# A change to a kernel

A Trainium2 kernel in raw Bass. Each change is traced through the code before it is run; then its result is given, and at the end why.

## The inputs

The reference program's inputs, by name, type and shape:

~~~text
r_dense_features: float32 [2048, 128]
ids: int32 [2048, 26]
tbl_0: float32 [125000, 128]
tbl_1: float32 [12500, 128]
tbl_2: float32 [1000, 128]
tbl_3: float32 [1250, 128]
tbl_4: float32 [1000, 128]
tbl_5: float32 [1000, 128]
tbl_6: float32 [1000, 128]
tbl_7: float32 [12500, 128]
tbl_8: float32 [1250, 128]
tbl_9: float32 [12500, 128]
tbl_10: float32 [1000, 128]
tbl_11: float32 [12500, 128]
tbl_12: float32 [1250, 128]
tbl_13: float32 [1250, 128]
tbl_14: float32 [12500, 128]
tbl_15: float32 [1250, 128]
tbl_16: float32 [1250, 128]
tbl_17: float32 [1250, 128]
tbl_18: float32 [1250, 128]
tbl_19: float32 [12500, 128]
tbl_20: float32 [12500, 128]
tbl_21: float32 [12500, 128]
tbl_22: float32 [1250, 128]
tbl_23: float32 [1000, 128]
tbl_24: float32 [1000, 128]
tbl_25: float32 [1000, 128]
W_top1: float32 [607, 512]
b_top1: float32 [512]
W_top2: float32 [512, 256]
b_top2: float32 [256]
W_top3: float32 [256, 1]
~~~

## The kernel

This version passes the check below. Parts that the changes do not touch are left out, as marked.

~~~python
import concourse.bass as bass
from concourse import mybir
from contextlib import ExitStack
BATCH = 2048
P = 128
NUM_TABLES = 26
F = NUM_TABLES + 1
FM = F - 1
PAIRS = F * FM // 2
LOOKED_UP = (4, 5, 6, 10, 23, 24)
GATHERED = tuple(f for f in range(NUM_TABLES) if f not in LOOKED_UP)
ORDER = (0,) + tuple(1 + f for f in GATHERED + LOOKED_UP)
X = len(LOOKED_UP)
NG = len(GATHERED)
ROWS = 1000
KT = 8
KP = ROWS // KT
B = 32
TILES = 4
GROUPS = BATCH // (P * TILES)
# ... lines 21 to 27 stand in the diff
NB = NG // TB
QB = 4
GB = QUADS // QB
ZC = [(c, min(P, PAIRS - c)) for c in range(0, PAIRS, P)]
# ... lines 32 to 42 stand in the diff
                identity_c, row_numbers_c, out):
    f32 = mybir.dt.float32
    f32r = mybir.dt.float32r
    i32 = mybir.dt.int32
    ALU = mybir.AluOpType
    RELU = mybir.ActivationFunctionType.Relu
    ctx = ExitStack()
    with ctx:
        def sb(name, shape, dt=f32):
            return ctx.enter_context(nc.sbuf_tensor(name, shape, dt))
        def bank(name):
            return ctx.enter_context(nc.psum_tensor(name, [P, 512], f32))
        def sem(name):
            return ctx.enter_context(nc.semaphore(name))
# ... lines 57 to 74 stand in the diff
        w2_sb = sb("w2_sb", [P, H1C, H2])
        w3_sb = sb("w3_sb", [P, H2C])
        b1_sb = sb("b1_sb", [P, H1C])
        b2_sb = sb("b2_sb", [P, H2C])
        y_sb = h2_t[0:1, 0, :]
        w1_dense2 = pairs_t[:, 2, :]
        staged = [h1_t[0:KP, 0:2, :].rearrange("p c n -> p (c n)"),
                  h1_t[0:KP, 2:4, :].rearrange("p c n -> p (c n)"),
                  pairs_t[0:KP, 0:2, :].rearrange("p c n -> p (c n)")]
        STAGED = len(staged)
        transpose_banks = [bank(f"transpose_bank{i}") for i in range(2)]
        lookup_banks = [bank(f"lookup_bank{i}") for i in range(2)]
        dots_banks = [bank(f"dots_bank{i}") for i in range(2)]
        layer_banks = [bank(f"layer_bank{i}") for i in range(2)]
        identity_loaded = sem("identity_loaded")
        numbers_loaded = sem("numbers_loaded")
        weights_loaded = sem("weights_loaded")
        table_staged = [sem(f"table_staged{s}") for s in range(STAGED)]
        hi_made = sem("hi_made")
        lo_made = sem("lo_made")
        memory_cleared = sem("memory_cleared")
        dense_weights_summed = sem("dense_weights_summed")
        indices_loaded = [sem(f"indices_loaded{t}") for t in range(TILES)]
        ids_loaded = [sem(f"ids_loaded{h}") for h in range(2)]
        dense_loaded = sem("dense_loaded")
        gathers_begun = sem("gathers_begun")
        gathered = [[sem(f"gathered{s}_{b}") for b in range(NB)] for s in range(2)]
        onehot_made = sem("onehot_made")
        looked_up = sem("looked_up")
        lookup_stored = sem("lookup_stored")
        transposed = sem("transposed")
        transposed_stored = sem("transposed_stored")
        dense_stored = sem("dense_stored")
        dots_done = sem("dots_done")
        dots_stored_act = sem("dots_stored_act")
        dots_stored_dve = sem("dots_stored_dve")
        dots_turned = sem("dots_turned")
        pairs_packed = sem("pairs_packed")
        pairs_transposed = sem("pairs_transposed")
        pairs_t_stored = sem("pairs_t_stored")
        layer_done = sem("layer_done")
        layer_stored = sem("layer_stored")
        out_stored = sem("out_stored")
        def looked_up_before(g, t, k=0):
# ... lines 119 to 124 stand in the diff
        LAST = (GROUPS - 1, TILES - 1)
        block = ctx.enter_context(nc.Block())
        @block.sync
        def _(sp):
            def load_indices(g, t):
                tile = g * TILES + t
                if counts(tile - 3):
# ... lines 132 to 141 stand in the diff
                before = looked_up_before(g, t)
                made = before if h else before - len(CHUNKS[(t + 1) % 2]) + HALF
                if counts(made):
# ... lines 145 to 151 stand in the diff
                load_ids(g, t, 0)
                load_ids(g, t, 1)
            def stage_table(x):
                s = x % STAGED
                if x >= STAGED:
                    sp.wait_ge(lo_made, x - STAGED + 1)
                full = KP // 16 * 16
                src = looked_up_tables[x].rearrange("(p k) d -> p (k d)", k=KT)
                sp.dma_start(staged[s][0:full, :], src[0:full, :]).then_inc(table_staged[s], 16)
                sp.dma_start(staged[s][full:KP, :], src[full:KP, :]).then_inc(table_staged[s], 16)
            load_indices(0, 0)
            stage_table(0)
            load_ids(0, 0, 0)
# ... lines 165 to 171 stand in the diff
            stage_table(4)
            load_indices(0, 1)
            stage_table(5)
            load_ids(0, 1, 0)
            sp.dma_start(w1_sb[:, 0, :], w1[0:P, :]).then_inc(weights_loaded, 16)
            sp.dma_start(w1_dense2, w1[P:2 * P, :]).then_inc(weights_loaded, 16)
            for c, (at, n) in enumerate(ZC):
                sp.dma_start(w1_sb[0:n, 1 + c, :], w1[2 * P + at:2 * P + at + n, :]).then_inc(weights_loaded, 16)
            sp.dma_start(w2_sb[:], w2.rearrange("(c p) n -> p c n", p=P)).then_inc(weights_loaded, 16)
            sp.dma_start(w3_sb[:], w3).then_inc(weights_loaded, 16)
            sp.dma_start(b1_sb[:], b1).then_inc(weights_loaded, 16)
            sp.dma_start(b2_sb[:], b2).then_inc(weights_loaded, 16)
            load_indices(0, 2)
# ... lines 185 to 196 stand in the diff
            def gather_tile(g, t):
                tile = g * TILES + t
                pool.wait_ge(indices_loaded[t], (g + 1) * 16)
                if counts(tile - 1):
                    pool.wait_ge(transposed, (tile - 1) * NB)
                pool.sem_inc(gathers_begun, 1)
                for n, f in enumerate(GATHERED):
                    nc.gpsimd.indirect_dma_start(
                        rows[:, t % 2, n, :], None, gathered_tables[n],
                        bass.IndirectOffsetOnAxis(indices[:, t, f:f + 1], 0)
                    ).then_inc(gathered[t % 2][n // TB], 16)
            for t in range(TILES):
                gather_tile(0, t)
            with pool.Fori(1, GROUPS) as g:
                for t in range(TILES):
                    gather_tile(g, t)
        @block.tensor
        def _(pe):
            def transpose_pairs(g, t, stored, bank=0):
                tile = g * TILES + t
                pe.wait_ge(pairs_packed, tile + 1)
                pe.wait_ge(transposed_stored, stored)
                for c, (at, n) in enumerate(ZC):
                    last = nc.tensor.transpose(transpose_banks[bank][0:n, c * P:(c + 1) * P],
                                               pairs[:, at:at + n], identity[:])
                last.then_inc(pairs_transposed, 1)
            def transpose_features(g, t, b):
                tile = g * TILES + t
                if b == 0:
                    if counts(tile):
                        pe.wait_ge(transposed_stored, tile * NB)
                elif b == 1:
                    if counts(tile - 1):
                        pe.wait_ge(pairs_t_stored, tile - 1)
                else:
                    pe.wait_ge(transposed_stored, tile * NB + b - 1)
                pe.wait_ge(gathered[t % 2][b], (g * 2 + t // 2 + 1) * 16 * TB)
                into = transpose_banks[(b + 1) % 2]
                for i in range(TB):
# ... lines 236 to 244 stand in the diff
            def look_up(g, t, k):
                x = CHUNKS[t % 2][k]
                before = looked_up_before(g, t, k)
                pe.wait_ge(onehot_made, before + 1)
                if counts(before - 1):
                    pe.wait_ge(lookup_stored, before - 1)
# ... lines 251 to 257 stand in the diff
                last.then_inc(looked_up, 1)
# ... lines 259 to 265 stand in the diff
                        pe.wait_ge(dots_stored_act, tile * GB + i - 1)
                        pe.wait_ge(dots_stored_dve, tile * GB + i - 1)
                    for b in range(QB):
                        quad = rows_t[:, t, i * QB + b, :, :]
                        last = nc.tensor.matmul(dots_banks[i % 2][0:3 * B + FM, b * 4 * FM:(b + 1) * 4 * FM],
                                                quad.rearrange("p j f -> p (j f)")[:, 1:1 + 3 * B + FM],
                                                quad[:, :, 0:FM], start=True, stop=True)
                    last.then_inc(dots_done, 1)
            def step(g, t, layer_3_of=None):
                transpose_features(g, t, 0)
                transpose_features(g, t, 1)
                for k in range(len(CHUNKS[(t + 1) % 2])):
                    look_up(*after(g, t), k)
# ... lines 279 to 318 stand in the diff
            dot_products(0, 0)
# ... lines 320 to 325 stand in the diff
            with pe.Fori(0, GROUPS - 1) as g:
# ... lines 327 to 365 stand in the diff
            return dots_banks[i % 2][B * j:B * j + FM, 0:QB * 4 * FM].rearrange(
                "p (b j f) -> p b j f", j=4, f=FM)[:, :, j, :]
        @block.scalar
        def _(act):
            def store_look_up(g, t, k):
                s = lookup_slot(t, k)
# ... lines 372 to 378 stand in the diff
                act.wait_ge(transposed, (g * TILES + t) * NB + b + 1)
# ... lines 380 to 392 stand in the diff
                for k in range(len(CHUNKS[(t + 1) % 2])):
                    store_look_up(*after(g, t), k)
# ... lines 395 to 401 stand in the diff
                    act.wait_ge(dots_turned, tile)
                for i in range(GB):
                    act.wait_ge(dots_done, tile * GB + i + 1)
# ... lines 405 to 427 stand in the diff
                if x >= 3:
                    store_look_up(0, 0, x - 3)
            store_dense(0, use=0, bank=0)
            step(0, 0)
            act.wait_ge(memory_cleared, 2)
# ... lines 433 to 467 stand in the diff
                h = k // HALF
                before = looked_up_before(g, t, k)
                dve.wait_ge(ids_loaded[h], (g * TILES + t + 1) * 16)
                if counts(before - 1):
                    dve.wait_ge(looked_up, before - 1)
            def make_onehot(t, k, n):
                return nc.vector.tensor_scalar(onehot[:, lookup_slot(t, k), n, :],
                                               ids[k // HALF][0:KP, k % HALF, :],
                                               row_numbers[:, n:n + 1], None, ALU.is_equal)
            def two_onehots(g, t, k):
                for one in (k, k + 1):
                    start_onehot(g, t, one)
                for n in range(KT):
                    last = nc.vector.tensor_scalar(onehot[:, :, n, :], ids[k // HALF][0:KP, :, :],
                                                   row_numbers[:, n:n + 1], None, ALU.is_equal)
                last.then_inc(onehot_made, 2)
            def whole_onehot(g, t, k):
                start_onehot(g, t, k)
                for n in range(KT):
                    last = make_onehot(t, k, n)
                last.then_inc(onehot_made, 1)
            def store_dots(g, t, i):
                tile = g * TILES + t
                dve.wait_ge(dots_done, tile * GB + i + 1)
                for j in DVE_BLOCKS:
                    last = nc.vector.tensor_copy(dots[B * j:B * j + FM, i * QB:(i + 1) * QB, :], dots_block(i, j))
                last.then_inc(dots_stored_dve, 1)
            def turn_dots(g, t):
                tile = g * TILES + t
                dve.wait_ge(dots_stored_act, (tile + 1) * GB)
                dve.wait_ge(dots_stored_dve, (tile + 1) * GB)
                nc.vector.transpose(turned[:, :, :], dots[:, :, :].rearrange("p q i -> p i q")
                                    ).then_inc(dots_turned, 1)
            def pack_pairs(g, t, features):
                tile = g * TILES + t
                if features[0] == 0:
                    dve.wait_ge(dots_turned, tile + 1)
                    if counts(tile):
                        dve.wait_ge(pairs_transposed, tile)
                for i in features:
                    last = nc.vector.tensor_copy(pairs[:, PAIR_AT[i]:PAIR_AT[i + 1]], turned[:, i, i:FM])
                if features[-1] == FM - 1:
                    last.then_inc(pairs_packed, 1)
            def store_pairs_t(g, t, bank=0):
                tile = g * TILES + t
                dve.wait_ge(pairs_transposed, tile + 1)
                for c in range(0, len(ZC), 2):
                    n = ZC[c][1]
                    cs = min(2, len(ZC) - c)
                    last = nc.vector.tensor_copy(
                        pairs_t[0:n, c:c + cs, t * P:(t + 1) * P],
                        transpose_banks[bank][0:n, c * P:(c + cs) * P].rearrange("p (c s) -> p c s", c=cs))
                last.then_inc(pairs_t_stored, 1)
            def step(g, t, dots_of, look_ups=True):
                ahead = after(g, t)
                if look_ups:
                    start_onehot(*ahead, 0)
                for i in range(GB):
                    store_dots(*dots_of, i)
                    if look_ups:
                        if i == GB // 2:
                            start_onehot(*ahead, 1)
                        for n in range(2):
                            j = (2 * i + n) % KT
                            last = make_onehot(ahead[1], (2 * i + n) // KT, j)
                            if j == KT - 1:
                                last.then_inc(onehot_made, 1)
                turn_dots(*dots_of)
                pack_pairs(*dots_of, range(FM // 2))
                if look_ups:
                    for k in range(2, len(CHUNKS[(t + 1) % 2])):
                        whole_onehot(*ahead, k)
                pack_pairs(*dots_of, range(FM // 2, FM))
            nc.vector.memset(dots[:], 0.0).then_inc(memory_cleared, 1)
            nc.vector.memset(rows_t[:, :, :, :, F:B], 0.0).then_inc(memory_cleared, 1)
            dve.wait_ge(numbers_loaded, 16)
            def make_lo(x):
                dve.wait_ge(table_staged[x % STAGED], (x // STAGED + 1) * 32)
                dve.wait_ge(hi_made, x + 1)
                nc.vector.tensor_tensor(table_lo[:, x, :], staged[x % STAGED], table_hi[:, x, :].bitcast(f32),
# ... lines 548 to 561 left out
            nc.vector.tensor_tensor(w1_sb[:, 0, :], w1_sb[:, 0, :], w1_dense2, ALU.add
                                    ).then_inc(dense_weights_summed, 1)
            step(0, 1, (0, 0))
            store_pairs_t(0, 0)
            step(0, 2, (0, 1))
            with dve.Fori(0, GROUPS - 1) as g:
                store_pairs_t(g, 1)
                step(g, 3, (g, 2))
                store_pairs_t(g, 2)
                step(g + 1, 0, (g, 3))
                store_pairs_t(g, 3)
                step(g + 1, 1, (g + 1, 0))
                store_pairs_t(g + 1, 0)
                step(g + 1, 2, (g + 1, 1))
            g, t = LAST
            store_pairs_t(g, 1)
            step(g, t, (g, 2), look_ups=False)
            store_pairs_t(g, 2, bank=1)
# ... lines 580 to 584 left out
def kernel(**inputs):
# ... lines 586 to 593 left out
    ids = np.asarray(inputs["ids"])
    arrays = {
        "dense": np.asarray(inputs["r_dense_features"]),
        "ids_tiles": ids.reshape(BATCH // P, P, NUM_TABLES),
        "ids_rows": ids.T[list(LOOKED_UP)],
        "w1": np.asarray(inputs["W_top1"])[w1_rows],
        "b1": np.asarray(inputs["b_top1"]).reshape(H1C, P).T,
        "w2": np.asarray(inputs["W_top2"]),
        "b2": np.asarray(inputs["b_top2"]).reshape(H2C, P).T,
        "w3": np.asarray(inputs["W_top3"]).reshape(H2C, P).T,
        "identity": np.eye(P, dtype=np.float32),
        "row_numbers": np.arange(ROWS, dtype=np.float32).reshape(KP, KT),
# ... lines 606 to 613 left out
    dlrm_kernel(nc, ap["dense"], ap["ids_tiles"], ap["ids_rows"], [ap[f"tbl_{f}"] for f in GATHERED],
# ... lines 615 to 618 left out
~~~

## The check

Each version is built for the chip and then run in the instruction-level simulator with its race detector on. The run must end, and the outputs must be finite and agree with the reference within bounds. A version can fail by a data race, a semaphore race, a deadlock, NaN or inf, wrong values, a read of memory that it has not written, or a refusal by the build. The simulator fills memory that was never written with NaN and refuses most reads of bytes that still belong to an earlier tile.

## Change 1, to the kernel above

~~~diff
--- before.py
+++ after.py
@@ -21,7 +21,7 @@
 ALL_TILES = GROUPS * TILES
 GS = P * TILES
 QUADS = P // 4
-PAIR_SAMPLES = 2 * P
+DUO_SAMPLES = 2 * P
 CHUNKS = ((0, 1, 2), (3, 4, 5))
 HALF = 2
 TB = 4
@@ -32,11 +32,11 @@
 PAIR_AT = [sum(FM - k for k in range(i)) for i in range(F)]
 H1, H2 = 512, 256
 H1C, H2C = H1 // P, H2 // P
-USE_L1 = 2
-USE_L2 = USE_L1 + H1C
+USE_DENSE = H1C
+USE_L2 = USE_DENSE + 1
 USE_L3 = USE_L2 + H2C
-USES = USE_L3
-assert USES % 2 == 0 and TILES == TB and NG % TB == 0 and NB % 2 == 1 and sum(len(c) for c in CHUNKS) == X
+USES = USE_L3 + 1
+assert USES % 2 == 0 and NG % TB == 0 and NB % 2 == 1 and sum(len(c) for c in CHUNKS) == X
 def counts(value):
     return not isinstance(value, int) or value > 0
 def dlrm_kernel(nc, dense, ids_tiles, ids_rows, gathered_tables, looked_up_tables, w1, b1, w2, b2, w3,
@@ -57,18 +57,18 @@
         identity = sb("identity", [P, P])
         row_numbers = sb("row_numbers", [KP, KT])
         indices = sb("indices", [P, TILES, NUM_TABLES], i32)
-        ids = [sb(f"ids{h}", [P, HALF, PAIR_SAMPLES], i32) for h in range(2)]
+        ids = [sb(f"ids{h}", [P, HALF, DUO_SAMPLES], i32) for h in range(2)]
         rows = sb("rows", [P, 2, NG, P])
-        dense_rows = sb("dense_rows", [P, TILES, P])
+        dense_rows = sb("dense_rows", [P, 2, P])
         table_hi = sb("table_hi", [KP, X, KT * P], f32r)
         table_lo = sb("table_lo", [KP, X, KT * P], f32r)
-        onehot = sb("onehot", [KP, 2, KT, PAIR_SAMPLES], f32r)
+        onehot = sb("onehot", [KP, 2, KT, DUO_SAMPLES], f32r)
         rows_t = sb("rows_t", [P, TILES, QUADS, 4, B])
         dots = sb("dots", [P, QUADS, FM])
         turned = sb("turned", [P, FM, B])
         pairs = sb("pairs", [P, PAIRS])
         pairs_t = sb("pairs_t", [P, len(ZC), GS])
-        dense_t = sb("dense_t", [P, 2, GS])
+        dense_t = sb("dense_t", [P, GS])
         h1_t = sb("h1_t", [P, H1C, GS])
         h2_t = sb("h2_t", [P, H2C, GS])
         w1_sb = sb("w1_sb", [P, 1 + len(ZC), H1])
@@ -119,6 +119,9 @@
             return (g * 2 + t // 2) * X + (len(CHUNKS[0]) if t % 2 else 0) + k
         def lookup_slot(t, k):
             return looked_up_before(0, t, k) % 2
+        def uses_before(g, t):
+            return 2 + (g * 2 + t // 2) * USES
+        SHIFTS = (-1, -2, USES - 3, USES - 4)
         def after(g, t):
             return (g, t + 1) if t + 1 < TILES else (g + 1, 0)
         BESIDE = ((2, 3), (4,), (), ())
@@ -132,10 +135,12 @@
                     sp.wait_ge(transposed, (tile - 3) * NB)
                 sp.dma_start(indices[:, t, :], ids_tiles[bass.ds(tile, 1), :, :].rearrange("a p f -> p (a f)")
                              ).then_inc(indices_loaded[t], 16)
-            def load_dense(g):
-                if counts(g):
-                    sp.wait_ge(dense_stored, g)
-                sp.dma_start(dense_rows[:], dense[bass.ds(g * GS, GS), :].rearrange("(t p) d -> p t d", p=P)
+            def load_dense(g, t):
+                duo = g * 2 + t // 2
+                if counts(duo):
+                    sp.wait_ge(dense_stored, duo)
+                sp.dma_start(dense_rows[:],
+                             dense[bass.ds(duo * DUO_SAMPLES, DUO_SAMPLES), :].rearrange("(t p) d -> p t d", p=P)
                              ).then_inc(dense_loaded, 16)
             def load_ids(g, t, h):
                 tables = CHUNKS[t % 2][h * HALF:(h + 1) * HALF]
@@ -145,7 +150,7 @@
                     sp.wait_ge(onehot_made, made)
                 sp.dma_start(ids[h][:, 0:len(tables), :],
                              ids_rows[tables[0]:tables[-1] + 1,
-                                      bass.ds(g * GS + (t // 2) * PAIR_SAMPLES, PAIR_SAMPLES)]
+                                      bass.ds(g * GS + (t // 2) * DUO_SAMPLES, DUO_SAMPLES)]
                              .partition_broadcast(P)).then_inc(ids_loaded[h], 16)
             def load_tile(g, t):
                 load_indices(g, t)
@@ -165,7 +170,7 @@
             sp.dma_start(row_numbers[:], row_numbers_c).then_inc(numbers_loaded, 16)
             stage_table(1)
             sp.dma_start(identity[:], identity_c).then_inc(identity_loaded, 16)
-            load_dense(0)
+            load_dense(0, 0)
             stage_table(2)
             load_ids(0, 0, 1)
             stage_table(3)
@@ -185,12 +190,13 @@
             load_ids(0, 1, 1)
             load_ids(0, 2, 0)
             load_ids(0, 2, 1)
+            load_dense(0, 2)
             load_tile(0, 3)
             with sp.Fori(1, GROUPS) as g:
-                load_tile(g, 0)
-                load_dense(g)
-                for t in range(1, TILES):
+                for t in range(TILES):
                     load_tile(g, t)
+                    if t % 2 == 0:
+                        load_dense(g, t)
         WEIGHT_LOADS = 2 + len(ZC) + 4
         @block.gpsimd
         def _(pool):
@@ -236,9 +242,9 @@
                     last = nc.tensor.transpose(into[:, i * P:(i + 1) * P], rows[:, t % 2, b * TB + i, :],
                                                identity[:])
                 last.then_inc(transposed, 1)
-            def transpose_dense(g, bank=1):
-                pe.wait_ge(dense_loaded, (g + 1) * 16)
-                for t in range(TILES):
+            def transpose_dense(duo, bank):
+                pe.wait_ge(dense_loaded, (duo + 1) * 16)
+                for t in range(2):
                     last = nc.tensor.transpose(layer_banks[bank][:, t * P:(t + 1) * P], dense_rows[:, t, :],
                                                identity[:])
                 last.then_inc(layer_done, 1)
@@ -251,7 +257,7 @@
                 s = lookup_slot(t, k)
                 for n in range(KT):
                     for half in (table_hi, table_lo):
-                        last = nc.tensor.matmul(lookup_banks[s][:, 0:PAIR_SAMPLES],
+                        last = nc.tensor.matmul(lookup_banks[s][:, 0:DUO_SAMPLES],
                                                 half[:, x, n * P:(n + 1) * P], onehot[:, s, n, :],
                                                 start=(n == 0 and half is table_hi),
                                                 stop=(n == KT - 1 and half is table_lo))
@@ -259,7 +265,7 @@
             def dot_products(g, t):
                 tile = g * TILES + t
                 pe.wait_ge(transposed_stored, (tile + 1) * NB)
-                pe.wait_ge(dense_stored, g + 1)
+                pe.wait_ge(dense_stored, g * 2 + t // 2 + 1)
                 pe.wait_ge(lookup_stored, (g * 2 + t // 2 + 1) * X)
                 for i in range(GB):
                     if counts(tile * GB + i - 1):
@@ -279,40 +285,46 @@
                     for b in BESIDE[k]:
                         transpose_features(g, t, b)
                     if k == 0 and layer_3_of is not None:
-                        layer_3(layer_3_of)
-            def layer_1(g, outputs, at=0, n=GS, banks_used=0):
+                        layer_3(*layer_3_of)
+            def layer_1(g, t, outputs, n=DUO_SAMPLES, shift=0):
+                before = uses_before(g, t)
+                at = t * P
                 for m in outputs:
-                    use = g * USES + USE_L1 + banks_used + m
-                    pe.wait_ge(layer_stored, use - 1)
-                    into = layer_banks[(USE_L1 + banks_used + m) % 2][:, 0:n]
-                    nc.tensor.matmul(into, w1_sb[:, 0, m * P:(m + 1) * P],
-                                     dense_t[:, bass.ds(g % 2, 1), at:at + n].rearrange("p g s -> p (g s)"),
+                    pe.wait_ge(layer_stored, before + shift + m - 1)
+                    into = layer_banks[(shift + m) % 2][:, 0:n]
+                    nc.tensor.matmul(into, w1_sb[:, 0, m * P:(m + 1) * P], dense_t[:, at:at + n],
                                      start=True, stop=False)
                     for c, (_, k) in enumerate(ZC):
                         last = nc.tensor.matmul(into, w1_sb[0:k, 1 + c, m * P:(m + 1) * P],
                                                 pairs_t[0:k, c, at:at + n], start=False,
                                                 stop=(c == len(ZC) - 1))
                     last.then_inc(layer_done, 1)
-            def layer_2(g, at=0, n=GS, banks_used=0):
-                pe.wait_ge(layer_stored, g * USES + banks_used + USE_L2)
+            def layer_2(g, t, n=DUO_SAMPLES, shift=0):
+                pe.wait_ge(layer_stored, uses_before(g, t) + shift + USE_L2)
+                at = t * P
                 for m in range(H2C):
-                    into = layer_banks[(banks_used + USE_L2 + m) % 2][:, 0:n]
+                    into = layer_banks[(shift + USE_L2 + m) % 2][:, 0:n]
                     for c in range(H1C):
                         last = nc.tensor.matmul(into, w2_sb[:, c, m * P:(m + 1) * P], h1_t[:, c, at:at + n],
                                                 start=(c == 0), stop=(c == H1C - 1))
                     last.then_inc(layer_done, 1)
-            def layer_3(g, at=0, n=GS, banks_used=0):
-                pe.wait_ge(layer_stored, g * USES + banks_used + USE_L3)
-                into = layer_banks[(banks_used + USE_L3) % 2]
+            def layer_3(g, t, n=DUO_SAMPLES, shift=0):
+                pe.wait_ge(layer_stored, uses_before(g, t) + shift + USE_L3)
+                at = t * P
+                into = layer_banks[(shift + USE_L3) % 2]
                 for c in range(H2C):
                     last = nc.tensor.matmul(into[0:1, 0:n], w3_sb[:, c:c + 1], h2_t[:, c, at:at + n],
                                             start=(c == 0), stop=(c == H2C - 1))
                 last.then_inc(layer_done, 1)
+            def finish_layer_1(g, t):
+                layer_1(g, t, (H1C - 1,))
+                pe.wait_ge(layer_stored, uses_before(g, t) + USE_DENSE - 1)
+                transpose_dense(g * 2 + t // 2 + 2, USE_DENSE % 2)
             for k in range(len(CHUNKS[0])):
                 pe.wait_ge(lo_made, k + 1)
                 look_up(0, 0, k)
             pe.wait_ge(identity_loaded, 16)
-            transpose_dense(0, bank=0)
+            transpose_dense(0, 0)
             pe.wait_ge(lo_made, X)
             step(0, 0)
             pe.wait_ge(memory_cleared, 2)
@@ -320,6 +332,7 @@
             step(0, 1)
             transpose_pairs(0, 0, 2 * NB - 1)
             dot_products(0, 1)
+            transpose_dense(1, 1)
             step(0, 2)
             pe.wait_ge(weights_loaded, WEIGHT_LOADS * 16)
             pe.wait_ge(dense_weights_summed, 1)
@@ -327,39 +340,48 @@
                 T = g * TILES
                 transpose_pairs(g, 1, (T + 3) * NB - 1)
                 dot_products(g, 2)
+                pe.wait_ge(pairs_t_stored, T + 2)
+                layer_1(g, 0, range(H1C - 1))
                 step(g, 3)
+                finish_layer_1(g, 0)
                 transpose_pairs(g, 2, (T + 4) * NB - 1)
                 dot_products(g, 3)
-                transpose_dense(g + 1)
-                step(g + 1, 0)
+                layer_2(g, 0)
+                step(g + 1, 0, layer_3_of=(g, 0))
                 transpose_pairs(g, 3, (T + 5) * NB - 1)
                 dot_products(g + 1, 0)
                 pe.wait_ge(pairs_t_stored, T + 4)
-                layer_1(g, (0, 1))
+                layer_1(g, 2, range(H1C - 1))
                 step(g + 1, 1)
-                layer_1(g, (2, 3))
+                finish_layer_1(g, 2)
                 transpose_pairs(g + 1, 0, (T + 6) * NB - 1)
                 dot_products(g + 1, 1)
-                layer_2(g)
-                step(g + 1, 2, layer_3_of=g)
+                layer_2(g, 2)
+                step(g + 1, 2, layer_3_of=(g, 2))
             g, t = LAST
             batches_before = (ALL_TILES - 1) * NB
             transpose_pairs(g, 1, batches_before - 1)
             dot_products(g, 2)
-            for b in range(NB - 1):
-                transpose_features(g, t, b)
+            transpose_features(g, t, 0)
+            transpose_features(g, t, 1)
+            pe.wait_ge(pairs_t_stored, ALL_TILES - 2)
+            layer_1(g, 0, range(H1C))
+            transpose_features(g, t, 2)
+            layer_2(g, 0, shift=SHIFTS[0])
+            transpose_features(g, t, 3)
+            layer_3(g, 0, shift=SHIFTS[0])
             transpose_pairs(g, 2, batches_before + NB - 2, bank=1)
             pe.wait_ge(pairs_t_stored, ALL_TILES - 1)
-            layer_1(g, range(H1C), n=GS - P, banks_used=-1)
-            layer_2(g, n=GS - P, banks_used=-1)
-            layer_3(g, n=GS - P, banks_used=-1)
             transpose_features(g, t, NB - 1)
             dot_products(g, t)
+            layer_1(g, 2, range(H1C), n=P, shift=SHIFTS[0])
+            layer_2(g, 2, n=P, shift=SHIFTS[1])
+            layer_3(g, 2, n=P, shift=SHIFTS[1])
             transpose_pairs(g, t, ALL_TILES * NB)
             pe.wait_ge(pairs_t_stored, ALL_TILES)
-            layer_1(g, range(H1C), at=GS - P, n=P, banks_used=USES - 2)
-            layer_2(g, at=GS - P, n=P, banks_used=USES - 2)
-            layer_3(g, at=GS - P, n=P, banks_used=USES - 2)
+            layer_1(g, t, range(H1C), n=P, shift=SHIFTS[2])
+            layer_2(g, t, n=P, shift=SHIFTS[3])
+            layer_3(g, t, n=P, shift=SHIFTS[3])
         ACT_BLOCKS = (0, 1, 2)
         DVE_BLOCKS = (3,)
         def dots_block(i, j):
@@ -372,7 +394,7 @@
                 act.wait_ge(looked_up, looked_up_before(g, t, k) + 1)
                 pair = rows_t[:, t - t % 2:t - t % 2 + 2, :, :, 1 + NG + CHUNKS[t % 2][k]]
                 nc.scalar.copy(pair.rearrange("p a q j -> p a j q"),
-                               lookup_banks[s][:, 0:PAIR_SAMPLES].rearrange("p (a j q) -> p a j q", a=2, j=4)
+                               lookup_banks[s][:, 0:DUO_SAMPLES].rearrange("p (a j q) -> p a j q", a=2, j=4)
                                ).then_inc(lookup_stored, 1)
             def store_features(g, t, b):
                 into = transpose_banks[(b + 1) % 2]
@@ -380,13 +402,12 @@
                 nc.scalar.copy(rows_t[:, t, :, :, 1 + b * TB:1 + (b + 1) * TB].rearrange("p q j f -> p f j q"),
                                into[:, :].rearrange("p (f j q) -> p f j q", f=TB, j=4)
                                ).then_inc(transposed_stored, 1)
-            def store_dense(g, use, bank=1):
+            def store_dense(t, use, bank):
                 act.wait_ge(layer_done, use + 1)
-                nc.scalar.copy(rows_t[:, :, :, :, 0].rearrange("p t q j -> p t j q"),
-                               layer_banks[bank][:, :].rearrange("p (t j q) -> p t j q", t=TILES, j=4)
-                               ).then_inc(dense_stored, 1)
-                nc.scalar.copy(dense_t[:, bass.ds(g % 2, 1), :].rearrange("p g s -> p (g s)"), layer_banks[bank][:, :]
-                               ).then_inc(layer_stored, 1)
+                src = layer_banks[bank][:, 0:DUO_SAMPLES]
+                nc.scalar.copy(rows_t[:, t:t + 2, :, :, 0].rearrange("p t q j -> p t j q"),
+                               src.rearrange("p (t j q) -> p t j q", t=2, j=4)).then_inc(dense_stored, 1)
+                nc.scalar.copy(dense_t[:, t * P:t * P + DUO_SAMPLES], src).then_inc(layer_stored, 1)
             def step(g, t, layer_3_of=None):
                 store_features(g, t, 0)
                 store_features(g, t, 1)
@@ -395,7 +416,7 @@
                     for b in BESIDE[k]:
                         store_features(g, t, b)
                     if k == 0 and layer_3_of is not None:
-                        store_layer_3(layer_3_of)
+                        store_layer_3(*layer_3_of)
             def store_dots(g, t):
                 tile = g * TILES + t
                 if counts(tile):
@@ -405,23 +426,31 @@
                     for j in ACT_BLOCKS:
                         last = nc.scalar.copy(dots[B * j:B * j + FM, i * QB:(i + 1) * QB, :], dots_block(i, j))
                     last.then_inc(dots_stored_act, 1)
-            def store_layer_1(g, outputs, at=0, n=GS, banks_used=0):
+            def store_layer_1(g, t, outputs, n=DUO_SAMPLES, shift=0):
+                before = uses_before(g, t)
+                at = t * P
                 for m in outputs:
-                    act.wait_ge(layer_done, g * USES + USE_L1 + banks_used + m + 1)
-                    nc.scalar.activation(h1_t[:, m, at:at + n], layer_banks[(USE_L1 + banks_used + m) % 2][:, 0:n], RELU,
+                    act.wait_ge(layer_done, before + shift + m + 1)
+                    nc.scalar.activation(h1_t[:, m, at:at + n], layer_banks[(shift + m) % 2][:, 0:n], RELU,
                                          bias=b1_sb[:, m:m + 1]).then_inc(layer_stored, 1)
-            def store_layer_2(g, at=0, n=GS, banks_used=0):
+            def store_layer_2(g, t, n=DUO_SAMPLES, shift=0):
+                before = uses_before(g, t)
+                at = t * P
                 for m in range(H2C):
-                    act.wait_ge(layer_done, g * USES + banks_used + USE_L2 + m + 1)
-                    nc.scalar.activation(h2_t[:, m, at:at + n],
-                                         layer_banks[(banks_used + USE_L2 + m) % 2][:, 0:n], RELU,
-                                         bias=b2_sb[:, m:m + 1]).then_inc(layer_stored, 1)
-            def store_layer_3(g, at=0, n=GS, banks_used=0):
-                act.wait_ge(layer_done, g * USES + banks_used + USE_L3 + 1)
-                nc.scalar.copy(y_sb[:, at:at + n], layer_banks[(banks_used + USE_L3) % 2][0:1, 0:n]
+                    act.wait_ge(layer_done, before + shift + USE_L2 + m + 1)
+                    nc.scalar.activation(h2_t[:, m, at:at + n], layer_banks[(shift + USE_L2 + m) % 2][:, 0:n],
+                                         RELU, bias=b2_sb[:, m:m + 1]).then_inc(layer_stored, 1)
+            def store_layer_3(g, t, n=DUO_SAMPLES, shift=0):
+                before = uses_before(g, t)
+                at = t * P
+                act.wait_ge(layer_done, before + shift + USE_L3 + 1)
+                nc.scalar.copy(y_sb[:, at:at + n], layer_banks[(shift + USE_L3) % 2][0:1, 0:n]
                                ).then_inc(layer_stored, 1)
-                act.wait_ge(layer_stored, g * USES + banks_used + USE_L3 + 1)
+                act.wait_ge(layer_stored, before + shift + USE_L3 + 1)
                 act.dma_start(out[0:1, bass.ds(g * GS + at, n)], y_sb[:, at:at + n]).then_inc(out_stored, 16)
+            def finish_layer_1(g, t):
+                store_layer_1(g, t, (H1C - 1,))
+                store_dense(t, uses_before(g, t) + USE_DENSE, USE_DENSE % 2)
             for x in range(X):
                 act.wait_ge(table_staged[x % STAGED], (x // STAGED + 1) * 32)
                 nc.scalar.copy(table_hi[:, x, :], staged[x % STAGED]).then_inc(hi_made, 1)
@@ -433,35 +462,43 @@
             store_dots(0, 0)
             step(0, 1)
             store_dots(0, 1)
+            store_dense(2, use=1, bank=1)
             step(0, 2)
             act.wait_ge(weights_loaded, WEIGHT_LOADS * 16)
             with act.Fori(0, GROUPS - 1) as g:
                 store_dots(g, 2)
+                store_layer_1(g, 0, range(H1C - 1))
                 step(g, 3)
+                finish_layer_1(g, 0)
                 store_dots(g, 3)
-                store_dense(g + 1, use=g * USES + 1)
-                step(g + 1, 0)
+                store_layer_2(g, 0)
+                step(g + 1, 0, layer_3_of=(g, 0))
                 store_dots(g + 1, 0)
-                store_layer_1(g, (0, 1))
+                store_layer_1(g, 2, range(H1C - 1))
                 step(g + 1, 1)
-                store_layer_1(g, (2, 3))
+                finish_layer_1(g, 2)
                 store_dots(g + 1, 1)
-                store_layer_2(g)
-                step(g + 1, 2, layer_3_of=g)
-                act.wait_ge(out_stored, (g + 1) * 16)
+                store_layer_2(g, 2)
+                step(g + 1, 2, layer_3_of=(g, 2))
+                act.wait_ge(out_stored, (g + 1) * 2 * 16)
             g, t = LAST
             store_dots(g, 2)
-            for b in range(NB - 1):
-                store_features(g, t, b)
-            store_layer_1(g, range(H1C), n=GS - P, banks_used=-1)
-            store_layer_2(g, n=GS - P, banks_used=-1)
-            store_layer_3(g, n=GS - P, banks_used=-1)
+            store_features(g, t, 0)
+            store_features(g, t, 1)
+            store_layer_1(g, 0, range(H1C))
+            store_features(g, t, 2)
+            store_layer_2(g, 0, shift=SHIFTS[0])
+            store_features(g, t, 3)
+            store_layer_3(g, 0, shift=SHIFTS[0])
             store_features(g, t, NB - 1)
             store_dots(g, t)
-            store_layer_1(g, range(H1C), at=GS - P, n=P, banks_used=USES - 2)
-            store_layer_2(g, at=GS - P, n=P, banks_used=USES - 2)
-            store_layer_3(g, at=GS - P, n=P, banks_used=USES - 2)
-            act.wait_ge(out_stored, (GROUPS + 1) * 16)
+            store_layer_1(g, 2, range(H1C), n=P, shift=SHIFTS[0])
+            store_layer_2(g, 2, n=P, shift=SHIFTS[1])
+            store_layer_3(g, 2, n=P, shift=SHIFTS[1])
+            store_layer_1(g, t, range(H1C), n=P, shift=SHIFTS[2])
+            store_layer_2(g, t, n=P, shift=SHIFTS[3])
+            store_layer_3(g, t, n=P, shift=SHIFTS[3])
+            act.wait_ge(out_stored, (ALL_TILES // 2 + 1) * 16)
         @block.vector
         def _(dve):
             def start_onehot(g, t, k):
~~~

### Trace

1. The diff, in its order.
- Constants: `PAIR_SAMPLES` becomes `DUO_SAMPLES` = 256. H1C=4, H2C=2, so USE_DENSE=4, USE_L2=5, USE_L3=7, USES=8.
- Buffers: `dense_rows` is [P,2,P], `dense_t` is [P,GS]. Both shrink.
- New `uses_before(g,t)` = 2+(2g+t//2)*8, and `SHIFTS` = (-1,-2,5,4).
- SP: `load_dense(g,t)` runs per duo, on `dense_stored` and `dense_loaded`.
- PE: `transpose_dense(duo,bank)`, layers over 256 columns, `finish_layer_1`; `layer_banks`, `layer_done`, `layer_stored`.
- ACT: matching stores, `store_dense(t,use,bank)`, `out_stored` counts.
- Tail: layers for duo (3,0), tile (3,2) and tile (3,3), using shifts.

2. Dense loads. Can `load_dense` overwrite rows still being transposed? It waits `sp.wait_ge(dense_stored, duo)`, so duos 0..duo-1 have been transposed and stored. For duo 1 that is count 1, from `store_dense(0, use=0, bank=0)`. PE waits `(duo + 1) * 16`; duo 2 needs 48, and load 2 cannot start before load 1 was consumed, so only one load is in flight. For PE's wait in `finish_layer_1(0, 0)`, SP needs `load_tile(1,0)`: indices wait for (4-3)*5=5 transposes, long met, and its ids need one-hots that DVE makes by step (0,2). For duo 3, SP also passes `load_tile(1,2)`, whose ids need the one-hots of (1,1), made in DVE's step (1,0); PE is by then past step (1,1). No cycle.

3. Dense stores. `store_dense(t, ...)` in `finish_layer_1(g,0)` writes `rows_t[:, 0:2]` column 0 and `dense_t[:, 0:256]` for group g+1. Is any old reader left? `dot_products(g,0)` and `(g,1)` precede `(g,2)` on PE, and ACT has waited for the dots of (g,2). The `dense_t` reader m=3 precedes the dense transpose whose `layer_done` ACT awaits; the Trainium skill's TensorE page says matmuls complete in program order. For t=2 the readers `dot_products(g,2)` and `(g,3)` were awaited by `store_dots(g,3)`. Counts: `dot_products(g+1,0)` needs 2g+3 dense stores, and 2+2g+1 have been made. Closed.

4. Layer uses in the loop. Duo 0 has before=2: m=0..2 are uses 2,3,4, m=3 is 5, dense is 6, layer 2 is 7 and 8, layer 3 is 9. Duo 1 starts at 10. Banks follow parity, since `before` is even. m=0 waits 1: use 0 in bank 0 is stored. Dense waits `before + 3`=5: uses 0..4 are stored, and bank 0 was last used by use 4. Layer 2 waits 7, layer 3 waits 9, each covering its inputs. ACT waits 3,4,5,6,7,8,9,10 for the same uses. A middle trip, g=1: before=18, same pattern. After three trips of two duos, 2+48=50 uses exist.

5. `pairs_t`. Layer 1 of (g,0) now starts before step (g,3). Are tiles 0 and 1 there? `pe.wait_ge(pairs_t_stored, T + 2)` follows `transpose_pairs(g, 1, ...)`, and DVE's next item is `store_pairs_t(g, 1)`, so it is reached. The next overwrite of tile 0 waits for `transpose_pairs(g+1,0)`, which PE issues after `finish_layer_1(g, 2)`. Closed.

6. `h1_t`, `h2_t` and `y_sb`. `y_sb` is `h2_t[0:1, 0, :]`. The output DMA of (g,0) reads columns 0:256 while `store_layer_2(g,2)` writes 256:512: disjoint. `act.wait_ge(out_stored, (g + 1) * 2 * 16)` demands both DMAs in full before the next trip. The final count is 6+3=9 DMAs, equal to 16//2+1. The h1 halves are disjoint too. Closed.

7. The tail, g=3, `uses_before(3,0)`=50, `uses_before(3,2)`=58, and `uses_before(3,3)`=58 because 3//2=1.
- `layer_1(g, 0, range(H1C))`: uses 50..53.
- `layer_2(g, 0, shift=-1)`: 50-1+5=54, 55. Layer 3: 56, bank 6%2=0.
- `layer_1(g, 2, ..., shift=-1)`: 57..60, banks 1,0,1,0.
- `layer_2(g, 2, shift=-2)`: 61, 62. `layer_3`: 58-2+7=63, bank 5%2=1.
- `layer_1(g, t, ..., shift=SHIFTS[2])`: 58+5=63 for m=0.

Is 63 free? No: it is the use of the preceding `layer_3`. The next true use is 64, since each tail part without a dense transpose has seven uses: 50+7+7=64. The label is one short.

8. Is the count perhaps made up elsewhere? Increments of `layer_done` in the tail: 4+2+1, then 4+2+1, giving 64 after the layer 3 of (3,2). No `transpose_dense` occurs in the tail. So the label stays one low, and shift 4 for layer 2 gives 67 where the true use is 68.

9. The result on ACT. `store_layer_3(g, 2, ..., shift=SHIFTS[1])` waits `layer_done` >= 58-2+7+1=64, copies bank 1, then waits `layer_stored` >= 64 and issues its DMA. Next, `store_layer_1(g, t, ...)` m=0 waits `layer_done` >= 58+5+0+1=64, already true. It reads `layer_banks[(5 + 0) % 2]`, bank 1, columns 0:128. PE writes exactly those bytes in `layer_1(g, t)` m=0, whose completion makes `layer_done` 65. Nothing on ACT waits for 65 before this read.

10. Does some other semaphore order them? Between `store_layer_3` of (3,2) and the m=0 activation ACT has no wait on `pairs_t_stored` or PE progress. PE's side waits `pairs_t_stored` >= 16 and `layer_stored` >= 58+5-1=62, neither of which needs use 63 to be stored. So PE's write is also unordered against the layer 3 copy from bank 1. For m=1 ACT waits 65, which is m=0's completion, and reads bank 0 while PE may be writing m=1 there. PE's m=2 wait of 64 and m=3 wait of 65 are one short as well.

11. Could this stop instead? Every affected wait is lower than the true count, so all are met: `layer_2` waits 67 and `layer_3` waits 58+4+7=69, with 71 stores in all. No hang. The increments of each semaphore here come from one engine in order, so the fault shows in memory accesses. The PSUM page of the Trainium skill also requires two engines on one bank and quadrant to be kept apart.

12. Remaining tail items. `transpose_pairs(g, 2, ..., bank=1)` waits 78 feature stores, covering b=2 in bank 1. b=4 follows `pairs_t_stored` >= 15, so bank 1 is free. These hold.

13. Weighing. Loop counts, dense staging and the output buffer hold. The certain fault is `SHIFTS[2]` and `SHIFTS[3]`, one too small: ACT's read of `layer_banks[1]` for tile (3,3) is unordered with PE's matmuls into it. Stale activations would also give wrong outputs for the last 128 samples, but the race detector meets the unordered pair first. The forecast is a data race in PSUM.

Verdict before the run: it fails with a data race (chance of passing: 3 in 100).

### Result

The version failed with a data race.

~~~text
PsumBankConflict: PSUM bank conflict (core 0): PE WRITE(layer_bank1) and the earlier Activation READ(layer_bank1) both use PSUM bank 7, partitions 0-31, and nothing orders them: the earlier instruction is Activation instruction #599 and engine PE is only synchronized with Activation instructions through #596.
Prior Instruction I-3012 : ACT Activation wait:S[layer_done]>=64 out=[dt.float32@h1_t_set+384:[[2048, 128], [1, 128]]] in=[dt.float32@layer_bank1_set:[[512, 128], [1, 128]], dt.float32@b1_sb_set:[[4, 128], [1, 1]], 1, 0] func=ActivationFunctionType.Relu  update:S[layer_stored]++1
Current Instruction I-2273 :  PE Matmult wait:S[layer_stored]>=62 out=[dt.float32@layer_bank1_set:[[512, 128], [1, 128]]] in=[dt.float32@dense_t_set+384:[[512, 128], [1, 128]], dt.float32@w1_sb_set:[[2048, 128], [1, 128]]] start_tensor_calc=True stop_tensor_calc=False tile_size=(128, 128) tile_position=(0, 0) 
~~~

## Trying a fix

Steps 7 and 9 found this: `SHIFTS[2]` puts tile (3,3)'s m=0 at use 63. Hence the Activation's `layer_done>=64`, the Matmult's `layer_stored>=62` and `layer_bank1` at column offset 384. The true use is 64; `SHIFTS[3]` is equally one short.

~~~diff
--- before.py
+++ after.py
@@ -122,5 +122,5 @@
         def uses_before(g, t):
             return 2 + (g * 2 + t // 2) * USES
-        SHIFTS = (-1, -2, USES - 3, USES - 4)
+        SHIFTS = (-1, -2, USES - 2, USES - 3)
         def after(g, t):
             return (g, t + 1) if t + 1 < TILES else (g + 1, 0)
~~~

Shifts 6 and 5 give tile (3,3) uses 64 to 67, then 68, 69 and 70, directly after 63 and ending at 71 stores. For m=0, PE waits for 63 stores, so use 62 has left bank 0, and ACT waits for 65 completions. No wait exceeds what its producer supplies. `out_stored` still ends at 9 DMAs. The residual risk is a second fault in the dense staging or the left-out lines; the recount of the printed lines shows none. Chance of passing: 93 in 100.

The patched version passed the check.

The run confirms the count in the simulator: with shifts 6 and 5 the version passes, and no second fault shows. It was not run on a chip. One detail of the reading above needs correcting: in the message the offset 384 belongs to `h1_t` and `dense_t`, and `layer_bank1` is read and written from its column 0. The patch cures the fault, since each wait on `layer_done` or `layer_stored` for the layers of tile (3,3) is now computed from the true number of its bank use. It gives up no intended overlap and keeps the change whole. `SHIFTS[0]` and `SHIFTS[1]` already matched the running count, so no other place needs mending.

## Why change 1 failed

With a shared ring of `layer_banks`, the label from which each wait is computed must equal the running use number. A tail part without a dense transpose takes seven uses, so the next part's shift against the same `uses_before` must rise by seven, from -1 to 6. Before the change, `banks_used=-1` followed by `banks_used=USES - 2` did that.

On a chip ACT may read the bank before the matmuls write it, so stale sums may reach the last 128 samples. The PSUM page of the Trainium skill also says that a collision corrupts reads. Not run on a chip.

The trace in hindsight. Step 7 decided it, by counting the uses of the tail against the labels. Steps 9 and 10 named the ACT read and the PE wait that the message prints. The total of 71 in step 11 holds on a recount. Step 13's further claim of wrong outputs for the last 128 samples was not tested, since the detector stopped first. The patched version, which differs only in `SHIFTS`, bears out in the simulator the closures of steps 2 to 6 and 12.

To carry over. When a change replaces per-group bank-use constants by shifts, number every use of the shared banks through the epilogue, where parts skip a use that the loop has, and compare each wait's label with that running count.
